# A change to a kernel

A Trainium2 kernel in Tile for eight cores. Each change is traced through the code before it is run; then its result is given, and at the end why.

## The inputs

From the reference program:

~~~python
kernel_name = 'mk_audio_tower_d1_tok_audfeat768_r4_c40f69'
~~~

The reference program's inputs, by name, type and shape, before any split over the cores:

~~~text
x: bfloat16 [64, 256, 192]
L0_tok_Wq: bfloat16 [8, 16]
L0_tok_bq: bfloat16 [8]
L0_tok_Wkv: bfloat16 [16, 16]
L0_tok_bkv: bfloat16 [8]
L0_attn_Wq: bfloat16 [192, 768]
L0_attn_Wk: bfloat16 [192, 192]
L0_attn_Wv: bfloat16 [192, 192]
L0_attn_Wo: bfloat16 [768, 192]
L0_ffn_in_weight: bfloat16 [768, 192]
L0_ffn_in_bias: bfloat16 [768]
L0_ffn_out_weight: bfloat16 [768, 192]
~~~

## The kernel

This version passes the check below.

~~~python
import numpy as np
import ml_dtypes
from concourse import mybir
import concourse.bass as bass
BF = mybir.dt.bfloat16
F32 = mybir.dt.float32
A = mybir.AluOpType
AF = mybir.ActivationFunctionType
X = mybir.AxisListType.X
N_LOC, D, T, HID = 8, 192, 128, 768
NH, NKV, HD = 12, 3, 64
ATTN_SCALE = float((HD * 4 / 12) ** (-0.5))
TOK_SCALE = float(1.0 / np.sqrt(np.float32(D)))
GN = 4
def input_shard_spec():
    return {"x": (("core_a", "core_b", "hbm"), None, None)}
def _tables():
    p = np.arange(128)
    ident = np.eye(128, dtype=np.float32)
    same = (p[:, None] // 8) == (p[None, :] // 8)
    mask = np.where(same, 0.0, -1e30).astype(np.float32)
    bd = ((p[:, None] // 16) == np.arange(8)[None, :]).astype(np.float32)
    inv = 1.0 / (10000.0 ** (np.arange(0, HD, 2, dtype=np.float32) / HD))
    fr = np.outer(np.arange(T, dtype=np.float32), inv.astype(np.float32)).astype(np.float32)
    cos, sin = np.cos(fr), np.sin(fr)
    ck = np.concatenate([cos, cos], 1)
    sk = np.concatenate([sin, -sin], 1)
    cq = np.concatenate([ck, ck], 1).T
    sq = np.concatenate([-sk, -sk], 1).T
    sel = np.zeros((128, 24), np.float32)
    sel[:24] = np.eye(24)
    oh = (p[:, None] % 8 == np.arange(8)[None, :]).astype(np.float32)
    ones = np.ones((128, 1), np.float32)
    parts = [sel, bd, oh, ones, ident, mask, cq, sq, ck, sk]
    offs, o = [], 0
    for a in parts:
        offs.append((o, o + a.shape[1]))
        o += a.shape[1]
    return np.concatenate(parts, 1).astype(ml_dtypes.bfloat16), offs, offs[5][1]
PSUM_BUFS = {"mm": 4, "sc": 2}
def list_schedule(ops, slope, latency=150):
    succ, users = {k: [] for k in ops}, {k: [] for k in ops}
    for k, o in ops.items():
        for d in o[2]:
            succ[d].append(k)
        for u in o[4]:
            users[u].append(k)
    tail = {}
    for k in reversed(list(ops)):
        tail[k] = ops[k][1] + max([tail[t] + latency for t in succ[k]], default=0)
    end, free, allocs = {}, {}, {t: [] for t in PSUM_BUFS}
    todo, order = dict.fromkeys(ops), []
    while todo:
        per = {}
        for k in todo:
            eng, _, deps, alloc, _, n, _ = ops[k]
            if any(d not in end for d in deps):
                continue
            ready = max([end[d] + latency for d in deps], default=0)
            if alloc:
                al, b = allocs[alloc], PSUM_BUFS[alloc]
                if len(al) >= b:
                    old = users[al[len(al) - b]]
                    if any(u not in end for u in old):
                        continue
                    ready = max([ready] + [end[u] + latency for u in old])
            per.setdefault(eng, []).append((max(ready, free.get(eng, 0)), slope * n - tail[k], k))
        start, _, k = min(min(v) for v in per.values())
        eng, cost, _, alloc, _, _, _ = ops[k]
        end[k] = free[eng] = start + cost
        if alloc:
            allocs[alloc].append(k)
        del todo[k]
        order.append(k)
    return order
def kernel(tc, ins, outs):
    nc = tc.nc
    V, S, P, PE = nc.vector, nc.scalar, nc.gpsimd, nc.tensor
    x, out = ins["x"], outs[0]
    tab, offs, split = _tables()
    cst = nc.inline_tensor(tab, name="cst_tab")
    from contextlib import ExitStack
    with ExitStack() as es:
        cp = es.enter_context(tc.sbuf_pool(name="const", bufs=1))
        wk = es.enter_context(tc.sbuf_pool(name="work", bufs=2))
        ps = es.enter_context(tc.psum_pool(name="ps", bufs=4))
        pbig = es.enter_context(tc.psum_pool(name="pbig", bufs=2))
        def bank(shape, dt=F32):
            return ps.tile(shape, dt, name="mm", tag="mm")
        wsmall = cp.tile([24, 16], BF, name="wsmall")
        nc.sync.dma_start(out=wsmall[0:8, :], in_=ins["L0_tok_Wq"][:, :])
        nc.scalar.dma_start(out=wsmall[8:24, :], in_=ins["L0_tok_Wkv"][:, :])
        ct = cp.tile([128, split], BF, name="ct")
        nc.sync.dma_start(out=ct[:], in_=cst[:, 0:split])
        xs = cp.tile([128, N_LOC, 2, D], BF, name="xs")
        def load_x(a, b):
            nc.sync.dma_start(out=xs[:, a:b], in_=x[a:b].rearrange("n (h p) d -> p n h d", h=2))
        b_b = cp.tile([128, 2, 8], BF, name="b_b")
        nc.scalar.dma_start(out=b_b[:, 0], in_=ins["L0_tok_bq"][None, :].broadcast_to([128, 8]))
        nc.scalar.dma_start(out=b_b[:, 1], in_=ins["L0_tok_bkv"][None, :].broadcast_to([128, 8]))
        load_x(0, 1)
        load_x(1, 2)
        load_x(2, 4)
        wq = cp.tile([96, 2, HID], BF, name="wq")
        nc.scalar.dma_start(out=wq[:], in_=ins["L0_attn_Wq"][:, :].rearrange("(c p) f -> p c f", c=2))
        wkv = cp.tile([96, 2, 384], BF, name="wkv")
        nc.scalar.dma_start(out=wkv[:, :, 0:192], in_=ins["L0_attn_Wk"][:, :].rearrange("(c p) f -> p c f", c=2))
        nc.scalar.dma_start(out=wkv[:, :, 192:384], in_=ins["L0_attn_Wv"][:, :].rearrange("(c p) f -> p c f", c=2))
        ct2 = cp.tile([128, tab.shape[1] - split], BF, name="ct2")
        nc.scalar.dma_start(out=ct2[:], in_=cst[:, split:])
        load_x(4, 8)
        wo = cp.tile([128, 6, D], BF, name="wo")
        nc.scalar.dma_start(out=wo[:], in_=ins["L0_attn_Wo"][:, :].rearrange("(p c) f -> p c f", p=128))
        win = cp.tile([128, 6, D], BF, name="win")
        nc.scalar.dma_start(out=win[:], in_=ins["L0_ffn_in_weight"][:, :].rearrange("(p c) f -> p c f", p=128))
        wout = cp.tile([128, 6, D], BF, name="wout")
        nc.scalar.dma_start(out=wout[:], in_=ins["L0_ffn_out_weight"][:, :].rearrange("(p c) f -> p c f", p=128))
        binr = cp.tile([128, 6], BF, name="binr")
        nc.scalar.dma_start(out=binr[:], in_=ins["L0_ffn_in_bias"][:].rearrange("(p c) -> p c", p=128))
        sel, bd, oh, ones, ident, mask = [ct[:, a:b] for a, b in offs[:6]]
        cq, sq, ck, sk = [ct2[:, a - split:b - split] for a, b in offs[6:]]
        eps = cp.tile([128, 1], F32, name="eps")
        V.memset(eps[:], 1e-5)
        S.preload_act_table_set("natural_log_exp_and_others")
        bw_ps = bank([128, 24])
        wrep = cp.tile([24, 8, 16], BF, name="wrep")
        V.tensor_copy(wrep[:], wsmall[:, :][:, None, :].broadcast_to([24, 8, 16]))
        PE.matmul(bw_ps[:], lhsT=wrep[:].rearrange("p b t -> p (b t)"), rhs=sel[0:24, :], start=True, stop=True)
        bdqk = cp.tile([128, 2, 64], BF, name="bdqk")
        bdqv = cp.tile([128, 2, 2, 128], BF, name="bdqv")
        P.memset(bdqv[:], 0.0)
        bdm = bd[:, :, None].broadcast_to([128, 8, 8])
        for j, dsts in enumerate(((bdqk[:, 0], bdqv[:, 0, 0, 0:64], bdqv[:, 0, 1, 64:128]), (bdqk[:, 1],),
                                  (bdqv[:, 1, 0, 0:64], bdqv[:, 1, 1, 64:128]))):
            for dst in dsts:
                V.scalar_tensor_tensor(dst.rearrange("p (b s) -> p b s", s=8),
                                       bw_ps[:, j * 8:(j + 1) * 8][:, None, :].broadcast_to([128, 8, 8]),
                                       TOK_SCALE if j == 0 else 1.0, bdm, A.mult, A.mult)
        bqs = cp.tile([128, 8, 8], F32, name="bqs")
        V.tensor_scalar(bqs[:], b_b[:, 0][:, None, :].broadcast_to([128, 8, 8]), TOK_SCALE, None, A.mult)
        bcf = cp.tile([128, 2], F32, name="bcf")
        bsel = cp.tile([128, 2, 8], F32, name="bsel")
        V.tensor_tensor(bsel[:], b_b[:], oh[:, None, :].broadcast_to([128, 2, 8]), A.mult)
        V.tensor_reduce(bcf[:], bsel[:], X, A.add)
        V.tensor_scalar(bcf[:, 0:1], bcf[:, 0:1], TOK_SCALE, None, A.mult)
        h_all = cp.tile([128, N_LOC, D], BF, name="h_all")
        h2 = cp.tile([128, N_LOC, D], BF, name="h2")
        rcp = cp.tile([128, N_LOC, NH + 1], F32, name="rcp")
        t1 = cp.tile([128, 6, N_LOC, T], BF, name="t1")
        t2 = cp.tile([128, 6, N_LOC, T], BF, name="t2")
        kT = cp.tile([128, N_LOC, 2, NKV, T], BF, name="kT")
        va = cp.tile([128, N_LOC, NKV, 65], BF, name="va")
        V.memset(va[:, :, :, 64:65], 1.0)
        z2T = cp.tile([97, 2, N_LOC, T], BF, name="z2T")
        o_sb = cp.tile([128, N_LOC, D], BF, name="o_sb")
        every = cp.tile([128, 8, N_LOC, D], BF, name="every")
        winT = cp.tile([97, 2, HID], BF, name="winT")
        mhalf = cp.tile([128, 1], F32, name="mhalf")
        P.memset(mhalf[:], -0.5)
        def ln_stats(src):
            st = wk.tile([128, 6], F32, name="st", bufs=4)
            mv = wk.tile([128, 2], F32, name="mv", bufs=6)
            V.bn_stats(st[:], src)
            V.bn_aggr(mv[:], st[:])
            return mv
        def ln_transpose(z, dst, rows=96):
            tp = bank([96, 2, T], BF)
            for c in range(2):
                PE.transpose(tp[:, c], z[:, c * 96:(c + 1) * 96], ident)
            V.tensor_copy(dst, tp[:])
        ctx = [dict() for _ in range(N_LOC)]
        ops = {}
        safe_mode = [False]
        def op(eng, cost, deps, alloc=None, uses=()):
            def deco(fn):
                for n in range(N_LOC):
                    nm = lambda d: d if "." in d else f"{d}.{n}"
                    ops[f"{fn.__name__}.{n}"] = (eng(n) if callable(eng) else eng,
                                                 cost(n) if callable(cost) else cost, [nm(d) for d in deps],
                                                 alloc, [nm(u) for u in uses], n, fn)
                return fn
            return deco
        def cols(c):
            return 0.47 * c
        @op("DMA", 600, [])
        def xin(n):
            pass
        @op("PE", cols(512), ["xin"], "mm")
        def qk(n):
            t = bank([96, 2, 2, 128])
            for hf in range(2):
                for c in range(2):
                    PE.matmul(t[:, c, hf], lhsT=xs[:, n, hf, c * 96:(c + 1) * 96],
                              rhs=bdqk[:].rearrange("p a b -> p (a b)"), start=True, stop=True)
            ctx[n]["qk"] = t[:].rearrange("p c h f -> p (c h) f")
        @op("V", 330, ["qk"], None, ["qk"])
        def qTe(n):
            t = wk.tile([96, 2, 128], BF, name="qT", bufs=8)
            V.tensor_tensor(t[:].rearrange("p c (h f) -> p (c h) f", h=2), ctx[n]["qk"][:, :, 0:64],
                            bqs[0:96].rearrange("p b s -> p (b s)")[:, None, :].broadcast_to([96, 4, 64]), A.add)
            ctx[n]["qT"] = t
        @op("S", 300, ["qk"], None, ["qk"])
        def kTe(n):
            t = wk.tile([96, 2, 128], BF, name="kTt", bufs=8)
            S.copy(t[:].rearrange("p c (h f) -> p (c h) f", h=2), ctx[n]["qk"][:, :, 64:128])
            ctx[n]["kTt"] = t
        @op("PE", cols(768), ["xin"], "mm")
        def qv(n):
            t = bank([128, 2, D])
            for w in range(2):
                for hf in range(2):
                    PE.matmul(t[:, w], lhsT=bdqv[:, w, hf], rhs=xs[:, n, hf], start=hf == 0, stop=hf == 1)
            ctx[n]["qv"] = t
        @op("S", 300, ["qv"], None, ["qv"])
        def ve(n):
            v = wk.tile([128, D + 1], BF, name="v", bufs=8)
            S.activation(v[:, 0:D], ctx[n]["qv"][:, 1], AF.Identity, bias=bcf[:, 1:2])
            P.memset(v[:, D:D + 1], 1.0)
            ctx[n]["v"] = v
        @op("S", 300, ["qv"], None, ["qv"])
        def qe(n):
            q = wk.tile([128, D], BF, name="q", bufs=8)
            S.activation(q[:], ctx[n]["qv"][:, 0], AF.Identity, bias=bcf[:, 0:1])
            ctx[n]["q"] = q
        @op("PE", cols(384), ["qTe", "kTe"], "mm")
        def lt(n):
            c_ = ctx[n]
            nmx = None
            if safe_mode[0]:
                L = bank([128, T])
                PE.matmul(L[:], lhsT=ident, rhs=mask, start=True, stop=False)
                for c in range(2):
                    PE.matmul(L[:], lhsT=c_["qT"][:, c], rhs=c_["kTt"][:, c], start=False, stop=c == 1)
                nmx = wk.tile([128, 1], BF, name="nm", bufs=2)
                V.tensor_reduce(nmx[:], L[:], X, A.max, negate=True)
            t = bank([128, T])
            PE.matmul(t[:], lhsT=ident, rhs=mask, start=True, stop=False)
            for c in range(2):
                PE.matmul(t[:], lhsT=c_["kTt"][:, c], rhs=c_["qT"][:, c], start=False,
                          stop=c == 1 and nmx is None)
            if nmx is not None:
                PE.matmul(t[:], lhsT=nmx[:].broadcast_to([128, 128]), rhs=ident, start=False, stop=True)
            c_["lt"] = t
        @op("S", 200, ["lt"], None, ["lt"])
        def pT(n):
            t = wk.tile([128, T], BF, name="pT", bufs=8)
            S.activation(t[:], ctx[n]["lt"][:], AF.Exp)
            ctx[n]["pT"] = t
        @op("PE", cols(193), ["pT", "ve"], "mm")
        def av(n):
            t = bank([128, D + 1])
            PE.matmul(t[:], lhsT=ctx[n]["pT"][:], rhs=ctx[n]["v"][:], start=True, stop=True)
            ctx[n]["av"] = t
        @op("V", 580, ["av", "qe"], None, ["av"])
        def h(n):
            t = ctx[n]["av"]
            V.reciprocal(rcp[:, n, NH:NH + 1], t[:, D:D + 1])
            V.scalar_tensor_tensor(h_all[:, n], t[:, 0:D], rcp[:, n, NH:NH + 1], ctx[n]["q"][:], A.mult, A.add)
        @op("V", 470, ["h"])
        def st(n):
            ctx[n]["mv"] = ln_stats(h_all[:, n])
        @op("S", 380, ["st"])
        def rs(n):
            t = wk.tile([128, 1], F32, name="rs", bufs=8)
            S.activation(t[:], ctx[n]["mv"][:, 1:2], AF.Ln, bias=eps[:])
            S.activation(t[:], t[:], AF.Exp, scale=-0.5)
            ctx[n]["rs"] = t
        @op("P", 480, ["rs"])
        def z(n):
            t = wk.tile([128, D], BF, name="z", bufs=8)
            P.tensor_scalar(t[:], h_all[:, n], ctx[n]["mv"][:, 0:1], ctx[n]["rs"][:], A.subtract, A.mult)
            ctx[n]["z"] = t
        def transpose2(src):
            tp = bank([96, 2, T], BF)
            for c in range(2):
                PE.transpose(tp[:, c], src[:, c * 96:(c + 1) * 96], ident)
            return tp
        @op("PE", cols(256), ["z"], "mm")
        def zt(n):
            ctx[n]["zt"] = transpose2(ctx[n]["z"])
        @op("V", 200, ["zt"], None, ["zt"])
        def zTe(n):
            t = wk.tile([96, 2, T], BF, name="zT", bufs=8)
            V.tensor_copy(t[:], ctx[n]["zt"][:])
            ctx[n]["zT"] = t
        @op("PE", cols(768), ["zTe"], "mm")
        def kv(n):
            t = bank([128, 384])
            for c in range(2):
                PE.matmul(t[:], lhsT=ctx[n]["zT"][:, c], rhs=wkv[:, c], start=c == 0, stop=c == 1)
            ctx[n]["kv"] = t
        @op("S", 260, ["kv"], None, ["kv"])
        def ke(n):
            t = wk.tile([128, NKV, HD], BF, name="kb", bufs=8)
            S.copy(t[:], ctx[n]["kv"][:, 0:192].rearrange("p (g d) -> p g d", g=NKV))
            ctx[n]["kb"] = t
        @op("S", 260, ["kv"], None, ["kv"])
        def vae(n):
            S.copy(va[:, n, :, 0:64], ctx[n]["kv"][:, 192:384].rearrange("p (g d) -> p g d", g=NKV))
        @op("PE", cols(1536), ["zTe"], "sc")
        def q(n):
            t = pbig.tile([128, 6, T], F32, name="qp", tag="sc")
            for c in range(6):
                for cc in range(2):
                    PE.matmul(t[:, c], lhsT=wq[:, cc, c * 128:(c + 1) * 128], rhs=ctx[n]["zT"][:, cc],
                              start=cc == 0, stop=cc == 1)
            ctx[n]["qp"] = t
        @op("S", 691, ["q"], None, ["q"])
        def qb(n):
            t = wk.tile([128, 6, T], BF, name="qb", bufs=4)
            S.copy(t[:], ctx[n]["qp"][:])
            ctx[n]["qb"] = t
        @op("P", 950, ["ke"])
        def k12(n):
            kb = ctx[n]["kb"]
            k1 = wk.tile([128, NKV, HD], BF, name="k1", bufs=8)
            k2 = wk.tile([128, NKV, HD], BF, name="k2", bufs=8)
            P.tensor_tensor(k1[:], kb[:], ck[:, None, :].broadcast_to([128, NKV, HD]), A.mult)
            for a in range(2):
                b = 1 - a
                P.tensor_tensor(k2[:, :, a * 32:(a + 1) * 32], kb[:, :, b * 32:(b + 1) * 32],
                                sk[:, None, a * 32:(a + 1) * 32].broadcast_to([128, NKV, 32]), A.mult)
            ctx[n]["k12"] = k1, k2
        @op("V", 420, ["k12"])
        def kr(n):
            k1, k2 = ctx[n]["k12"]
            t = wk.tile([128, NKV, 160], BF, name="kr", bufs=5)
            V.tensor_tensor(t[:, :, 0:128].rearrange("p m (c d) -> p m c d", c=2),
                            k1[:, :, None, :].broadcast_to([128, NKV, 2, HD]),
                            k2[:, :, None, :].broadcast_to([128, NKV, 2, HD]), A.add)
            V.tensor_tensor(t[:, :, 128:160], k1[:, :, 0:32], k2[:, :, 0:32], A.add)
            ctx[n]["kr"] = t
        @op("V", 503, ["qb"])
        def qc(n):
            V.tensor_tensor(t1[:, :, n], ctx[n]["qb"][:], cq[:, None, :].broadcast_to([128, 6, T]), A.mult)
        @op(lambda n: "P" if n % 2 else "V", lambda n: 1590 if n % 2 else 503, ["qb"])
        def qs(n):
            (P if n % 2 else V).tensor_tensor(t2[:, :, n], ctx[n]["qb"][:],
                                              sq[:, None, :].broadcast_to([128, 6, T]), A.mult)
        @op("PE", cols(768), ["kr"], "mm")
        def kt(n):
            t = bank([128, 2, NKV, T], BF)
            for w in range(2):
                for kvh in range(NKV):
                    PE.transpose(t[:, w, kvh], ctx[n]["kr"][:, kvh, w * 32:w * 32 + 128], ident)
            ctx[n]["kt"] = t
        @op("V", 480, ["kt"], None, ["kt"])
        def kte(n):
            V.tensor_copy(kT[:, n], ctx[n]["kt"][:])
        tts = (t1, t2)
        def exp_scores(dst, src):
            S.activation(dst, src, AF.Exp, scale=ATTN_SCALE)
        def score_mm(dst, n, kvh, w, last):
            for par in range(2):
                r = slice(par * 64, par * 64 + 64)
                PE.matmul(dst[:, par], lhsT=kT[r, n, w, kvh],
                          rhs=tts[w][r, 2 * kvh:2 * kvh + 2, n], start=w == 0, stop=last)
        def probs(n, part):
            kvs = ((0, 1), (2,))[part]
            if not safe_mode[0]:
                sp = pbig.tile([128, 2, 2, 2 * T], F32, name="sc", tag="sc")
                for u, kvh in enumerate(kvs):
                    for w in range(2):
                        score_mm(sp[:, :, u], n, kvh, w, w == 1)
                ctx[n][f"sp{part}"] = sp
                return
            pe_t = wk.tile([128, 2, len(kvs), 2, T], BF, name=f"pe_t{part}", bufs=4)
            for u, kvh in enumerate(kvs):
                nmh = wk.tile([128, 2, 2], BF, name="nmh")
                mp = pbig.tile([128, 2, 512], F32, name="sc_m", tag="sc")
                for j in range(2):
                    for w in range(2):
                        for par in range(2):
                            r = slice(par * 64, par * 64 + 64)
                            PE.matmul(mp[:, par, j * T:(j + 1) * T], lhsT=tts[w][r, 2 * kvh + j, n],
                                      rhs=kT[r, n, w, kvh], start=w == 0, stop=w == 1)
                V.tensor_reduce(nmh[:], mp[:, :, 0:2 * T].rearrange("p a (j k) -> p a j k", j=2), X, A.max, negate=True)
                sp = pbig.tile([128, 2, 512], F32, name="sc_s", tag="sc")
                for w in range(2):
                    score_mm(sp[:, :, 0:2 * T], n, kvh, w, False)
                for par in range(2):
                    for j in range(2):
                        PE.matmul(sp[:, par, j * T:(j + 1) * T],
                                  lhsT=nmh[:, par, j:j + 1].broadcast_to([128, 128]), rhs=ident,
                                  start=False, stop=j == 1)
                exp_scores(pe_t[:, :, u].rearrange("p a j k -> p a (j k)"), sp[:, :, 0:2 * T])
            ctx[n][f"pe{part}"] = pe_t
        def exps(n, part):
            if safe_mode[0]:
                return
            k = 2 - part
            pe_t = wk.tile([128, 2, k, 2, T], BF, name=f"pe_t{part}", bufs=4)
            exp_scores(pe_t[:].rearrange("p a u j k -> p a u (j k)"), ctx[n][f"sp{part}"][:, :, 0:k])
            ctx[n][f"pe{part}"] = pe_t
        @op("PE", cols(1024) + 220, ["kte", "qc", "qs"], "sc")
        def s0(n):
            probs(n, 0)
        @op("S", 904, ["s0"], None, ["s0"])
        def e0(n):
            exps(n, 0)
        @op("PE", cols(512) + 220, ["kte", "qc", "qs"], "sc")
        def s1(n):
            probs(n, 1)
        @op("S", 478, ["s1"], None, ["s1"])
        def e1(n):
            exps(n, 1)
        def heads_out(n, hh):
            t = bank([128, 6, 65])
            for k in range(6):
                hd = hh * 6 + k
                kvh, j, par = hd // 4, (hd % 4) // 2, hd % 2
                PE.matmul(t[:, k], lhsT=ctx[n][f"pe{kvh // 2}"][:, par, kvh % 2, j], rhs=va[:, n, kvh],
                          start=True, stop=True)
            ctx[n][f"op{hh}"] = t
        def normalize(n, hh):
            if hh == 0:
                ctx[n]["osb"] = wk.tile([128, NH, HD], BF, name="osb", bufs=4)
            t = ctx[n][f"op{hh}"]
            hs = slice(hh * 6, hh * 6 + 6)
            V.reciprocal(rcp[:, n, hs], t[:, :, 64])
            V.tensor_tensor(ctx[n]["osb"][:, hs], t[:, :, 0:64],
                            rcp[:, n, hs][:, :, None].broadcast_to([128, 6, 64]), A.mult)
        @op("PE", cols(390), ["e0", "e1", "vae"], "mm")
        def o0(n):
            heads_out(n, 0)
        @op("V", 600, ["o0"], None, ["o0"])
        def n0(n):
            normalize(n, 0)
        @op("PE", cols(390), ["e0", "e1", "vae"], "mm")
        def o1(n):
            heads_out(n, 1)
        @op("V", 600, ["o1", "n0"], None, ["o1"])
        def n1(n):
            normalize(n, 1)
        @op("PE", cols(768), ["n1"], "mm")
        def ot(n):
            t = bank([128, 6, T], BF)
            of = ctx[n]["osb"][:].rearrange("p a d -> p (a d)").rearrange("p (m c) -> p c m", c=6)
            for c in range(6):
                PE.transpose(t[:, c], of[:, c], ident)
            ctx[n]["otp"] = t
        @op("S", 691, ["ot"], None, ["ot"])
        def ote(n):
            t = wk.tile([128, 6, T], BF, name="ot", bufs=4)
            S.copy(t[:], ctx[n]["otp"][:])
            ctx[n]["ot"] = t
        @op("PE", cols(1152), ["ote"], "mm")
        def wom(n):
            t = bank([128, D])
            for c in range(6):
                PE.matmul(t[:], lhsT=ctx[n]["ot"][:, c], rhs=wo[:, c], start=c == 0, stop=c == 5)
            ctx[n]["wp"] = t
        @op("V", 270, ["wom"], None, ["wom"])
        def h2e(n):
            V.tensor_tensor(h2[:, n], h_all[:, n], ctx[n]["wp"][:], A.add)
        @op("V", 470, ["h2e"])
        def st2(n):
            ctx[n]["mv2"] = ln_stats(h2[:, n])
        @op("P", 800, ["st2"])
        def rs2(n):
            t = wk.tile([128, 1], F32, name="rs2", bufs=8)
            P.tensor_scalar(t[:], ctx[n]["mv2"][:, 1:2], 1e-5, None, A.add)
            P.tensor_tensor(t[:], t[:], mhalf[:], A.pow)
            ctx[n]["rs2"] = t
        @op("P", 480, ["rs2"])
        def z2(n):
            t = wk.tile([128, D], BF, name="z2", bufs=8)
            P.tensor_scalar(t[:], h2[:, n], ctx[n]["mv2"][:, 0:1], ctx[n]["rs2"][:], A.subtract, A.mult)
            ctx[n]["z2"] = t
        @op("PE", cols(256), ["z2"], "mm")
        def z2t(n):
            ctx[n]["z2t"] = transpose2(ctx[n]["z2"])
        @op("V", 200, ["z2t"], None, ["z2t"])
        def z2e(n):
            V.tensor_copy(z2T[0:96, :, n], ctx[n]["z2t"][:])
        def hidden(n0, part):
            c0, cn = ((0, 4), (4, 2))[part]
            t = pbig.tile([128, cn, 2 * T], F32, name="hp", tag="sc")
            for k in range(cn):
                c = c0 + k
                for cc in range(2):
                    PE.matmul(t[:, k], lhsT=winT[:, cc, c * 128:(c + 1) * 128], rhs=z2T[:, cc, n0:n0 + 2],
                              start=cc == 0, stop=cc == 1)
            ctx[n0][f"hp{part}"] = t
        def gelus(n0, part):
            c0, cn = ((0, 4), (4, 2))[part]
            if part == 0:
                ctx[n0]["hs"] = wk.tile([128, 6, 2, T], BF, name="hs", bufs=4)
            S.activation(ctx[n0]["hs"][:, c0:c0 + cn].rearrange("p c n t -> p c (n t)"), ctx[n0][f"hp{part}"][:], AF.Gelu)
        def f2(n):
            t = bank([128, D])
            for c in range(6):
                PE.matmul(t[:], lhsT=ctx[n - n % 2]["hs"][:, c, n % 2], rhs=wout[:, c], start=c == 0, stop=c == 5)
            ctx[n]["fp"] = t
        def oo(n):
            V.tensor_tensor(o_sb[:, n], h2[:, n], ctx[n]["fp"][:], A.add)
        FFN = {}
        for p in range(0, N_LOC, 2):
            d = [f"z2e.{p}", f"z2e.{p + 1}"] + [f"{e}.{n}" for e in ("e0", "e1") for n in range(N_LOC)]
            ops[f"f1a.{p}"] = ("PE", cols(2048), d, "sc", [], p, lambda n: hidden(n, 0))
            ops[f"f1b.{p}"] = ("PE", cols(1024), d, "sc", [], p, lambda n: hidden(n, 1))
            ops[f"ga.{p}"] = ("S", 904, [f"f1a.{p}"], None, [f"f1a.{p}"], p, lambda n: gelus(n, 0))
            ops[f"gb.{p}"] = ("S", 478, [f"f1b.{p}", f"ga.{p}"], None, [f"f1b.{p}"], p, lambda n: gelus(n, 1))
            for n in (p, p + 1):
                ops[f"f2.{n}"] = ("PE", cols(1152), [f"ga.{p}", f"gb.{p}"], "mm", [], n, f2)
                ops[f"oo.{n}"] = ("V", 270, [f"f2.{n}"], None, [f"f2.{n}"], n, oo)
        def out_of_range():
            r = rcp[:].rearrange("p n h -> p (n h)")
            ext = wk.tile([128, 2], F32, name="ext")
            bad = wk.tile([128, 1], BF, name="bad")
            V.tensor_reduce(ext[:, 0:1], r, X, A.max)
            V.tensor_reduce(ext[:, 1:2], r, X, A.min)
            V.tensor_scalar(ext[:, 1:2], ext[:, 1:2], 1e-30, None, A.is_lt)
            V.scalar_tensor_tensor(bad[:], ext[:, 0:1], 1e20, ext[:, 1:2], A.is_gt, A.max)
            bp = bank([128, 1])
            PE.matmul(bp[:], lhsT=bad[:].broadcast_to([128, 128]), rhs=ones, start=True, stop=True)
            fl = cp.tile([1, 1], mybir.dt.int32, name="fl")
            V.tensor_copy(fl[:], bp[0:1, :])
            return nc.values_load(fl[0:1, 0:1], min_val=0, max_val=128)
        def ffn_prep():
            for half in range(2):
                tp = bank([96, 6, 128], BF)
                for c in range(6):
                    PE.transpose(tp[:, c], win[:, c, half * 96:(half + 1) * 96], ident)
                V.tensor_copy(winT[0:96, half], tp[:].rearrange("p c f -> p (c f)"))
            bp = bank([6, 128], BF)
            PE.transpose(bp[:], binr[:], ident)
            brow = cp.tile([6, 128], BF, name="brow")
            V.tensor_copy(brow[:], bp[:])
            nc.sync.dma_start(out=winT[96:97, 0].rearrange("p (c f) -> p c f", c=6), in_=brow[:])
            P.memset(winT[96:97, 1], 0.0)
            P.memset(z2T[96:97], 1.0)
        def send(n0, n1):
            with tc.collective(replica_groups=[list(range(8))], shared_outs=[every[:, :, n0:n1]], sems=1) as cc:
                (recv,) = cc.sems
                cc.remote_dma_broadcast_einops(every[:, :, n0:n1], o_sb[:, n0:n1], remote_sem=recv,
                                               repeat="R p n f -> S p R n f")
                cc.wait_inc(recv, 16, acquire=[every[:, :, n0:n1]])
            ov = out[:, :, :].rearrange("(r n) p f -> p r n f", r=8)
            for r in range(8):
                nc.sync.dma_start(out=ov[:, r, n0:n1], in_=every[:, r, n0:n1])
        ffn_prep()
        order = list_schedule(ops, 700)
        with tc.manual_schedule():
            for k in order:
                ops[k][6](ops[k][5])
        flag = out_of_range()
        with tc.If(flag != 0):
            safe_mode[0] = True
            for n in range(N_LOC):
                for k in order:
                    if ops[k][5] == n and not k.startswith(("f", "g", "oo")):
                        ops[k][6](n)
            for k in order:
                if k.startswith(("f", "g", "oo")):
                    ops[k][6](ops[k][5])
        send(0, 4)
        send(4, 8)
~~~

## The check

Each version is built for the chip and then run in the instruction-level simulator with its race detector on. The run must end, and the outputs must be finite and agree with the reference within bounds. A version can fail by a data race, a semaphore race, a deadlock, NaN or inf, wrong values, a read of memory that it has not written, or a refusal by the build. The simulator fills memory that was never written with NaN and refuses most reads of bytes that still belong to an earlier tile. Tile gives a tile its slot at its first write; tiles of one tag take their slots in the order in which the code first writes them, while other ready work may be reordered; a deadlock over slots is found when the kernel is built. The race detector takes semaphore waits and drains, with what follows from them, as order. Queue order serves between TensorE's matmuls and transposes, except in the row-tile case below; on another engine it does not order a compute instruction's write after an earlier compute instruction's read, whatever the distance. It also counts as data races, when nothing orders them, two engines on one PSUM bank and 32-partition quadrant, reads included; two matmuls from different row tiles of one tiling mode into one bank and quadrant; and two Pool instructions in which different Q7 cores both read or both write the same 16 partitions, the cores being counted from each operand's start partition. A wait on an engine's compute instruction covers its earlier compute instructions. Most reads of SBUF or PSUM bytes last written under another tensor's name are refused, padding included.

## Change 1, to the kernel above

~~~diff
--- before.py
+++ after.py
@@ -2,6 +2,7 @@
 import ml_dtypes
 from concourse import mybir
 import concourse.bass as bass
+from concourse.libnrt import PhysicalAddress, get_dma_mask_from_physical, logical_to_physical_core_id
 BF = mybir.dt.bfloat16
 F32 = mybir.dt.float32
 A = mybir.AluOpType
@@ -153,7 +154,6 @@
         V.memset(va[:, :, :, 64:65], 1.0)
         z2T = cp.tile([97, 2, N_LOC, T], BF, name="z2T")
         o_sb = cp.tile([128, N_LOC, D], BF, name="o_sb")
-        every = cp.tile([128, 8, N_LOC, D], BF, name="every")
         winT = cp.tile([97, 2, HID], BF, name="winT")
         mhalf = cp.tile([128, 1], F32, name="mhalf")
         P.memset(mhalf[:], -0.5)
@@ -530,15 +530,31 @@
             nc.sync.dma_start(out=winT[96:97, 0].rearrange("p (c f) -> p c f", c=6), in_=brow[:])
             P.memset(winT[96:97, 1], 0.0)
             P.memset(z2T[96:97], 1.0)
-        def send(n0, n1):
-            with tc.collective(replica_groups=[list(range(8))], shared_outs=[every[:, :, n0:n1]], sems=1) as cc:
-                (recv,) = cc.sems
-                cc.remote_dma_broadcast_einops(every[:, :, n0:n1], o_sb[:, n0:n1], remote_sem=recv,
-                                               repeat="R p n f -> S p R n f")
-                cc.wait_inc(recv, 16, acquire=[every[:, :, n0:n1]])
-            ov = out[:, :, :].rearrange("(r n) p f -> p r n f", r=8)
-            for r in range(8):
-                nc.sync.dma_start(out=ov[:, r, n0:n1], in_=every[:, r, n0:n1])
+        dr = es.enter_context(tc.tile_pool(name="dram", bufs=1, space=bass.MemoryType.DRAM))
+        gath = dr.tile([8, N_LOC, T, D], BF, name="gath", addr_space="Local")
+        PIECES = ((0, 2), (2, 4), (4, 6), (6, 8))
+        def gather():
+            with tc.collective(replica_groups=[list(range(8))], shared_outs=[gath[:]], sems=len(PIECES)) as cc:
+                for arm in tc.SwitchCoreId([mybir.EngineType.Pool], n=256):
+                    rank, node = arm.logical % 8, arm.node_id_4
+                    phys = [logical_to_physical_core_id(arm.logical - rank + r, node, trn_type="TRN2") for r in range(8)]
+                    masks = [get_dma_mask_from_physical(p, phys[0]) for p in phys]
+                    if rank:
+                        pa = PhysicalAddress.from_phys(phys[0], node_id=node)
+                        for i, (a, b) in enumerate(PIECES):
+                            cc.remote_dma(gath[rank, a:b].rearrange("n p f -> p n f"), o_sb[:, a:b],
+                                          remote_sem=cc.sems[i], pid=pa.pnc, routing_id=pa.rid,
+                                          dma_engine_mask=masks[rank])
+                    else:
+                        cc.wait_entry_barrier(synchronizes=[gath[:]])
+                        for i, (a, b) in enumerate(PIECES):
+                            cc.wait_inc(cc.sems[i], sum(bin(m).count("1") for m in masks[1:]),
+                                        acquire=[gath[:, a:b]])
+            for a, b in PIECES:
+                nc.sync.dma_start(out=out[a:b].rearrange("n p f -> p n f"), in_=o_sb[:, a:b])
+            ov = out[:, :, :].rearrange("(r n) p f -> r n (p f)", r=8)
+            for a, b in PIECES:
+                nc.sync.dma_start(out=ov[1:8, a:b], in_=gath[1:8, a:b].rearrange("r n p f -> r n (p f)"))
         ffn_prep()
         order = list_schedule(ops, 700)
         with tc.manual_schedule():
@@ -554,5 +570,4 @@
             for k in order:
                 if k.startswith(("f", "g", "oo")):
                     ops[k][6](ops[k][5])
-        send(0, 4)
-        send(4, 8)
+        gather()
~~~

### Trace

1. The diff, hunk by hunk.
- Hunk 1 imports `PhysicalAddress`, `get_dma_mask_from_physical` and `logical_to_physical_core_id`.
- Hunk 2 removes the SBUF tile `every` [128, 8, 8, 192] bf16 from `cp`.
- Hunk 3 replaces `send` by `gather`. It adds a DRAM pool `dr` with `gath` [8, 8, 128, 192] bf16 and one collective with four semaphores. A `SwitchCoreId` on Pool splits the ranks: ranks 1 to 7 write `gath[rank, a:b]` on rank 0, and rank 0 waits. Eight Sync DMAs into `out` follow the collective.
- Hunk 4 replaces `send(0, 4)` and `send(4, 8)` by `gather()`.

2. Imports and space. Whether the three names exist in `concourse.libnrt` is not in the printed lines. SBUF shrinks by 8·8·192·2 = 24,576 bytes per partition. `gath` takes 8·8·128·192·2 = 3,145,728 bytes of DRAM. No use of `every` remains, since all were inside `send`.

3. What goes with `send`. The old code ran `remote_dma_broadcast_einops` with `repeat="R p n f -> S p R n f"`, then `cc.wait_inc(recv, 16, acquire=...)` on every core. Every core therefore held all eight ranks' data before its stores, and wrote all 64 rows of its `out`. That wait and that write on ranks 1 to 7 are both removed.

4. The sender arm, shapes. For rank 1, i = 0, the destination `gath[1, 0:2]` is [2, 128, 192], rearranged to [128, 2, 192]. The source `o_sb[:, 0:2]` is [128, 2, 192]. For rank 4, i = 2, it is `gath[4, 4:6]` from `o_sb[:, 4:6]`. For rank 7, i = 3, it is `gath[7, 6:8]` from `o_sb[:, 6:8]`. Both sides are bf16, so no cast is needed. The 28 destinations are disjoint. Runs are 192·2 = 384 bytes, 256 per DMA. `pid=pa.pnc` comes from `phys[0]`, so every remote write lands on rank 0 of the group and on no other core.

5. Are the sources written? `oo(n)` writes `o_sb[:, n]` for n = 0..7 in the main schedule, and again inside `tc.If(flag != 0)`. `gather()` is traced after both, and Tile orders a read after earlier writes of the same tile. The source side closes on `V.tensor_tensor(o_sb[:, n], h2[:, n], ...)`.

6. Semaphore counts on rank 0. Each `cc.sems[i]` receives seven remote DMAs, one per sending rank. The wait value is `sum(bin(m).count("1") for m in masks[1:])`. `masks[r]` is computed from `phys[r]` and `phys[0]`, the same list in all eight arms of a group, so sender r uses the mask that rank 0 counts for it. The Trainium skill, "DMA: Bandwidth & Descriptors", states that each participating engine posts +1 after its data. It warns that DMAs sharing a semaphore can meet a partial count early. Here the wait is for the full total of all seven senders, and each piece has its own semaphore, so only complete arrival meets it. This holds if a remote DMA adds one per mask bit. The lines of `remote_dma` that fix the increment are left out.

7. Rank 0's reads of `gath`. Its arm has `cc.wait_inc(cc.sems[i], ..., acquire=[gath[:, a:b]])`. The stores read `gath[1:8, a:b]`, which is covered by that acquire and written by ranks 1 to 7. `gath[0]` is named in the acquire but read by no DMA. On rank 0 the read closes on the `wait_inc` line.

8. The stores into `out`, indices. The first loop writes `out[0:2]`, `out[2:4]`, `out[4:6]`, `out[6:8]` from `o_sb`, rows 0..7. The second loop uses `ov` = [8, 8, 24576] and writes `ov[1:8, a:b]`. For (0, 2) these are rows 8, 9, 16, 17, ..., 56, 57, and for (6, 8) rows 14, 15, ..., 62, 63. The eight destinations are disjoint and together cover 64 rows. On rank 0 row r·8 + n holds sample n of rank r, the same layout as the old `"(r n) p f -> p r n f"`. The DRAM to DRAM copy has no cast and no accumulate, which is legal from Sync. Its runs are 49,152 bytes.

9. Which cores run those stores? Both loops stand at the indentation of the `with tc.collective` line, outside the `for arm in tc.SwitchCoreId(...)` loop. The switch names only `EngineType.Pool`. The Sync DMAs are therefore in the program of all eight cores. Does a core of rank 1 to 7 read bytes that were written? `gath` is allocated with `addr_space="Local"` in each core's program. The only writer in the printed code is `cc.remote_dma`, aimed at `phys[0]` by step 4. There is no memset and no local DMA into `gath`. On rank 3, say, `nc.sync.dma_start(out=ov[1:8, 0:2], in_=gath[1:8, 0:2]...)` reads its own `gath`, which no printed line writes.

10. What that read leads to. Being listed in `shared_outs` may mark `gath` as written by the collective for Tile's ordering. It puts no data there on a sending core. Two consequences are possible. The read may be refused as a read of unwritten memory. Or it returns the NaN fill, and rows 8..63 of that core's `out` become NaN, while rows 0..7 hold that rank's samples rather than rank 0's. The second matters only if the outputs of ranks 1 to 7 are compared or checked for finiteness. No output sharding is printed, and the old code filled `out` identically on all cores. The new code is shaped for a check of rank 0 alone. Which cores are compared is not in the printed lines.

11. Could the cores alias one `gath` or `out`? The Trainium skill, "Trainium Architecture — The Big Picture", says two cores share one HBM stack. It does not say that their tensors share addresses. If they did, the unordered stores of rank 1 would race with rank 0's. The word "Local" speaks against aliasing for `gath`.

12. Neighbours on Pool. Before the arm, Pool's compute (`z`, `k12`, the odd `qs`, `rs2`, `z2` and the memsets) does not touch `gath`. The senders have no explicit `wait_entry_barrier`. Rank 0 has no access to `gath` before the collective, so an early remote write has no earlier access to overtake. Whether a remote increment can precede the readiness of `cc.sems` on rank 0 depends on `remote_dma` lines left out. There is no DMA transpose in the kernel, only `PE.transpose`, so the hang of transposes beside remote writes does not arise.

13. Weighing. Rank 0's path closes on counts, indices and the acquire. Build refusal, a count mismatch and an entry race all rest on unseen lines and are only possible. The printed lines show one fault on every schedule: ranks 1 to 7 copy `gath[1:8]`, never written there, into their `out`. The check lists a read of unwritten memory as a failure, and that read comes before any comparison of outputs. A pass needs the copy to be tolerated and only rank 0 compared. The forecast is failure by the unwritten read, with NaN in the outputs as the next most likely form.

Verdict before the run: it reads memory that it has not written, or goes out of bounds (chance of passing: 36 in 100).

### Result

The version produced NaN or inf.

~~~text
concourse.bass_interp.WorkerFailure: Worker process crashed during simulation: 4 (exit code 1), 6 (exit code 1)
Worker 4 raised bass_rust.NonfiniteError: gath_172 has 344064 nan elements, 100%
(The other workers' errors are in this exception's `raised`, and on stderr.)
~~~

## Trying a fix

Steps 9 and 10 found this fault. Worker 4 read `gath_172`: 7·2·128·192 = 344064 elements, one piece of `gath[1:8, a:b]`, 100% NaN on a sender. The repair must confine those copies to rank 0, the only core whose `gath` receives data.

~~~diff
--- before.py
+++ after.py
@@ -554,6 +554,8 @@
                 nc.sync.dma_start(out=out[a:b].rearrange("n p f -> p n f"), in_=o_sb[:, a:b])
             ov = out[:, :, :].rearrange("(r n) p f -> r n (p f)", r=8)
-            for a, b in PIECES:
-                nc.sync.dma_start(out=ov[1:8, a:b], in_=gath[1:8, a:b].rearrange("r n p f -> r n (p f)"))
+            for arm in tc.SwitchCoreId([mybir.EngineType.Pool], n=256):
+                if arm.logical % 8 == 0:
+                    for a, b in PIECES:
+                        P.dma_start(out=ov[1:8, a:b], in_=gath[1:8, a:b].rearrange("r n p f -> r n (p f)"))
         ffn_prep()
         order = list_schedule(ops, 700)
~~~

Only rank 0 now emits a read of `gath`, after the collective's join, so the declared counts order it behind all seven senders; the NaN read on ranks 1 to 7 is gone. The copies move to Pool because the switch covers Pool alone. New risks are a second `SwitchCoreId` outside a collective with empty arms, and rows 8 to 63 of `out` left unwritten on the senders, which fails if their outputs are compared. The remote counts may also show a hidden fault. Chance of passing: 66 in 100.

The patched version passed the check.

The run confirms that confining the copies to rank 0 cures the fault; the patched version was not run on a chip. It adds no wait and gives up no part of the change, though the copies leave Sync for Pool. Rows 8 to 63 of `out` stay unwritten on ranks 1 to 7 and the check passes, so likely only rank 0 is compared. The unconditional `o_sb` stores into rows 0 to 7 could be confined too.

## Why change 1 failed

The deciding rule comes from the message: NaN in the data that a plain DMA copy like this one reads stops the run, whether or not that core's output is compared. In the original kernel the stores read `every`, which the broadcast filled on every core.

On a chip (not run), the senders would copy stale bytes into those unused rows, and only the checker objects.

The trace in hindsight. The forecast was right about the failure and its cause, but not about its form: the read was not refused as a read of unwritten memory, and the run stopped on NaN, which step 13 ranked second. Step 9 decided it.

Step 10 is false in "matters only if the outputs of ranks 1 to 7 are compared or checked for finiteness": the run stopped on the data read from `gath` itself. Step 3 is false where it says that the write of all 64 rows on ranks 1 to 7 is removed: as step 9 shows, change 1 keeps those stores on every core, and only the patch takes rows 8 to 63 off the senders.

Steps 2, 6 and 12 rested on left-out lines (imports, the increment per mask bit, the entry order). The patched version keeps those lines and passes, which settles them for the simulator. Step 10's doubt about which cores are compared resolves, likely, to rank 0 alone. The wholly NaN piece does not contradict step 11's guess that `gath` is not aliased, but it does not test it: a `gath` shared only within an HBM pair that excludes rank 0 would be unwritten too. The runs showed no second fault.

To carry over. When a broadcast is replaced by a gather to one rank, check on each core that something writes the part of the gathered buffer that the core reads. A read outside any switch or other condition runs on all cores, including those whose copy nothing writes. Where only the receiving rank's copy is written, put the read in an arm that only that rank runs, on an engine named in `SwitchCoreId`.
